# A change to a kernel

A Trainium2 kernel in raw Bass. Each change is traced through the code before it is run; then its result is given, and at the end why.

## The kernel

This version passes the check below. Parts that the changes do not touch are left out, as marked.

~~~python
import concourse.bass as bass
from concourse import mybir
from contextlib import ExitStack
def rwkv_swiglu_kernel(nc: bass.Bass, xT: bass.AP, x: bass.AP, params: bass.AP, wk: bass.AP, wv: bass.AP,
                       wr: bass.AP, wo: bass.AP, wg: bass.AP, wu: bass.AP, wd: bass.AP, out: bass.AP):
    f32 = mybir.dt.float32
    f32r = mybir.dt.float32r
    i32 = mybir.dt.int32
    ALU = mybir.AluOpType
    ACT = mybir.ActivationFunctionType
    P = 128
# ... lines 12 to 18 stand in the diff
    NH = 3
    SCALE = 1.0 / 127.0
    EPS = 1e-5
    EXACT = 4096.0
    START = -1e38
    DECAY, FIRST, MIX = 0, 1, 2
    K, V, R = range(3)
    IN_NEW, IN_OLD, OUT_OLD, OUT_NEW = range(4)
    xT_v = xT.rearrange("(h p) t -> p h t", p=P)
    x_v = x.rearrange("(n p) c -> p n c", p=P)
    out_v = out.rearrange("(n p) c -> p n c", p=P)
    ctx = ExitStack()
    with ctx:
        def sb(name, shape, dt=f32):
            return ctx.enter_context(nc.sbuf_tensor(name, shape, dt))
        def ps(name, shape):
            return ctx.enter_context(nc.psum_tensor(name, shape, f32))
# ... lines 36 to 41 stand in the diff
        neg_decay = sb("neg_decay", [P, CH])
        eps = sb("eps", [P, 1])
        wkT = sb("wkT", [P, CH, C])
        wrT = sb("wrT", [P, CH, C])
        wvT = sb("wvT", [P, CH, C])
        woT = sb("woT", [P, CH, C])
        wg_i = sb("wg_i", [P, CH, H], i32)
        wu_i = sb("wu_i", [P, CH, H], i32)
        wd_i = sb("wd_i", [P, NM, C], i32)
# ... lines 51 to 63 stand in the diff
        mix = sb("mix", [P, 3, CH, N])
        pmax = sb("pmax", [P, CH, N + 1])
        state = sb("state", [P, 2, CH, N + 1])
        gap = sb("gap", [P, CH, N])
        wts = sb("wts", [P, 4, CH, N])
        kv = sb("kv", [P, CH, N])
# ... lines 70 to 76 stand in the diff
        stats1 = sb("stats1", [P, NT, 6])
        mv1 = sb("mv1", [P, NT, 2])
        lnv1 = sb("lnv1", [P, NT])
        rstd1 = sb("rstd1", [P, NT])
        shift1 = sb("shift1", [P, NT])
        x1 = sb("x1", [P, NT, C])
        x1hi = sb("x1hi", [P, CH, N], f32r)
# ... lines 84 to 89 stand in the diff
        stats2 = sb("stats2", [P, NT, 6])
        mv2 = sb("mv2", [P, NT, 2])
        lnv2 = sb("lnv2", [P, NT])
        rstd2 = sb("rstd2", [P, NT])
        shift2 = sb("shift2", [P, NT])
        y = sb("y", [P, NT, C])
        bank_a = ps("bank_a", [P, 2, N])
        bank_b = ps("bank_b", [P, 2, N])
        bank_c = ps("bank_c", [P, 2, N])
        bank_d = ps("bank_d", [P, 2, N])
        attn = bank_b[:, :, :].rearrange("p b (n c) -> p (b n) c", c=C)
        ffn = bank_a[:, :, :].rearrange("p b (n c) -> p (b n) c", c=C)
        par_in = sem("par_in")
# ... lines 103 to 108 stand in the diff
        decay_exp = sem("decay_exp")
        decay_ready = sem("decay_ready")
        consts_ready = sem("consts_ready")
        ident_zero = sem("ident_zero")
        ident_ready = sem("ident_ready")
# ... lines 114 to 123 stand in the diff
        k_ready = sem("k_ready")
        r_ready = sem("r_ready")
        v_ready = sem("v_ready")
        pmax_carried = sem("pmax_carried")
# ... lines 128 to 131 left out
        state_carried = sem("state_carried")
# ... lines 133 to 139 left out
        ln_ready = sem("ln_ready")
        rec_ready = sem("rec_ready")
        recv_ready = sem("recv_ready")
        gated = sem("gated")
        rwkv_ready = sem("rwkv_ready")
        attn_ready = sem("attn_ready")
        res1_ready = sem("res1_ready")
        stats1_ready = sem("stats1_ready")
        mv1_ready = sem("mv1_ready")
# ... lines 149 to 151 left out
        x1_ready = sem("x1_ready")
        x1T_ready = sem("x1T_ready")
        x1hi_ready = sem("x1hi_ready")
        x1lo_ready = sem("x1lo_ready")
# ... lines 156 to 159 left out
        hhi_ready = sem("hhi_ready")
        hlo_ready = sem("hlo_ready")
        hlo_last_ready = sem("hlo_last_ready")
        ffn_ready = sem("ffn_ready")
        res2_ready = sem("res2_ready")
        stats2_ready = sem("stats2_ready")
        mv2_ready = sem("mv2_ready")
# ... lines 167 to 169 left out
        y_ready = sem("y_ready")
# ... lines 171 to 190 stand in the diff
            load_xrow(0)
            sp.dma_start(woT[:, :, :], wo.rearrange("(h p) d -> p h d", p=P)).then_inc(wo_in, 16)
# ... lines 193 to 202 stand in the diff
            store(NC - 1)
            sp.wait_ge(stored, 16 * NC)
        @block.gpsimd
# ... lines 206 to 227 stand in the diff
                diff(c, 1)
# ... lines 229 to 231 left out
            def round_(j, ffn, nxt):
                if nxt and first(j):
                    mix_chunk(j + 1)
                if ffn:
                    for m in range(4):
                        low_part(j - 1, m)
                if not first(j):
                    numerator(j, 0)
                    numerator(j, 1)
                if ffn:
# ... lines 242 to 248 stand in the diff
            nc.gpsimd.memset(ident[:, :], 0.0).then_inc(ident_zero, 1)
            pool.wait_ge(ident_zero, 1)
# ... lines 251 to 263 stand in the diff
        @block.scalar
        def _(sc):
# ... lines 266 to 277 stand in the diff
                    for h in range(CH):
                        scale_dx(c, i, h)
            def norm1(c):
                sc.wait_ge(shift1_ready, c + 1)
# ... lines 282 to 290 stand in the diff
                    if not first(c):
# ... lines 292 to 332 stand in the diff
                    if ffn:
                        silu(j - 1, m)
                    if m == 0:
                        receptance(j, 0)
                    if ffn and m > 0:
# ... lines 338 to 349 stand in the diff
                    hid_high(j - 1, NM - 1)
# ... lines 351 to 356 stand in the diff
                if ffn:
                    rstd(j - 1, mv2, lnv2, rstd2, mv2_ready, lnv2_ready, rstd2_ready)
                rstd(j, mv1, lnv1, rstd1, mv1_ready, lnv1_ready, rstd1_ready)
                norm1(j)
                if nxt:
                    weights(j + 1, 0)
                x1_high(j, 0)
                x1_high(j, 1)
                if nxt:
                    weights(j + 1, 1)
            def exact_ffn_weights():
                sc.wait_ge(ffn_in, 48)
# ... lines 369 to 394 stand in the diff
                silu(NC - 1, m)
                if m > 0:
                    hid_high(NC - 1, m - 1)
                if m == 2:
                    norm2(NC - 2, range(NT))
# ... lines 400 to 507 stand in the diff
                dve.wait_ge(up_ready, c * NM + (m + 1))
                if m >= NH:
# ... lines 510 to 535 stand in the diff
                    if ffn:
# ... lines 537 to 558 left out
                if first(j):
# ... lines 560 to 564 left out
                if ffn:
                    last_low_part(j - 1)
                divide(j, 1)
                if ffn:
                    residual2(j - 1)
# ... lines 570 to 581 stand in the diff
                if ffn:
                    shift_rows2(j - 1)
                if nxt:
# ... lines 585 to 588 left out
                    exp_args(j + 1, 1, (IN_NEW, IN_OLD))
                x1_low(j, 0)
                x1_low(j, 1)
# ... lines 592 to 612 stand in the diff
            dve.wait_ge(decay_ready, 1)
# ... lines 614 to 616 left out
            gaps(0, 1)
# ... lines 618 to 644 stand in the diff
                        if not (isinstance(c, int) and c < 2):
                            pe.wait_ge(res2_ready, (c - 1) * 2)
                    elif i == V:
                        pe.wait_ge(num_parts, c * CH)
                for d in halves:
# ... lines 650 to 672 stand in the diff
            def gate_up(c, tiles, full):
                if 0 in tiles:
                    if first(c):
                        pe.wait_ge(gap_ready, 2 * CH)
                    elif not (isinstance(c, int) and c == NC - 1):
                        pe.wait_ge(gap_ready, c * CH + 2 * CH)
                for m in tiles:
                    for w, bank, ready in ((wg_f if full else wg_r, bank_a, gate_ready),
                                           (wu_f if full else wu_r, bank_b, up_ready)):
                        if not (first(c) and m < 2):
                            pe.wait_ge(act_ready if bank is bank_a else hid_ready, c * NM + (m - 1))
                        for part, part_ready in ((x1hi, x1hi_ready), (x1lo, x1lo_ready)):
# ... lines 685 to 692 stand in the diff
            def down(c, full):
                w = wd_f if full else wd_r
                pe.wait_ge(act_ready, c * NM + NM)
                for m in range(NM):
                    pe.wait_ge(hhi_ready, c * NM + (m + 1))
                    if m < NM - 1:
# ... lines 699 to 717 stand in the diff
            def round_(j, ffn, nxt):
                if ffn:
                    with pe.If(any_wide == 0):
# ... lines 721 to 755 stand in the diff
            with pe.Else():
                ffn_products(NC, True)
def kernel(**inputs):
# ... lines 759 to 764 left out
    xT[:, 1:] = x.T
    arrays = {
        "xT": xT,
        "x": x,
        "params": np.stack([a["attn_time_decay"], a["attn_time_first"], a["attn_time_mix_k"].reshape(-1),
                            a["attn_time_mix_v"].reshape(-1), a["attn_time_mix_r"].reshape(-1)])
                  .reshape(5, -1, 128).transpose(2, 0, 1),
        "wk": a["attn_Wk"].T, "wv": a["attn_Wv"].T, "wr": a["attn_Wr"].T, "wo": a["attn_Wo"].T,
        "wg": a["ffn_w_gate"].T, "wu": a["ffn_w_up"].T, "wd": a["ffn_w_down"].T,
# ... lines 774 to 782 left out
~~~

## The check

Each version is built for the chip and then run in the instruction-level simulator with its race detector on. The run must end, and the outputs must be finite and agree with the reference within bounds. A version can fail by a data race, a semaphore race, a deadlock, NaN or inf, wrong values, a read of memory that it has not written, or a refusal by the build. The simulator fills memory that was never written with NaN and refuses most reads of bytes that still belong to an earlier tile. The race detector takes semaphore waits and drains, with what follows from them, as order. Queue order serves between TensorE's matmuls and transposes, except in the row-tile case below; on another engine it does not order a compute instruction's write after an earlier compute instruction's read, whatever the distance. It also counts as data races, when nothing orders them, two engines on one PSUM bank and 32-partition quadrant, reads included; two matmuls from different row tiles of one tiling mode into one bank and quadrant; and two Pool instructions in which different Q7 cores both read or both write the same 16 partitions, the cores being counted from each operand's start partition. A wait on an engine's compute instruction covers its earlier compute instructions. Most reads of SBUF or PSUM bytes last written under another tensor's name are refused, padding included.

## Change 1, to the kernel above

~~~diff
--- before.py
+++ after.py
@@ -12,7 +12,7 @@
     T, C = x.shape
     H = wd.shape[0]
     N = 512
-    NC = T // N
+    NC = T // N + 1
     CH = C // P
     NT = N // P
     NM = H // P
@@ -36,6 +36,7 @@
         def sem(name):
             return ctx.enter_context(nc.semaphore(name))
         xt = sb("xt", [P, CH, N + 1])
+        xt0 = sb("xt0", [P, CH, N // 2 + 1])
         xrow = sb("xrow", [P, NT, C])
         par = sb("par", [P, 5, CH])
         decay = sb("decay", [P, CH])
@@ -51,13 +52,13 @@
         wg_r = sb("wg_r", [P, CH, H], f32r)
         wu_r = sb("wu_r", [P, CH, H], f32r)
         wd_r = sb("wd_r", [P, NM, C], f32r)
-        wg_f = wg_i[:, :, :].bitcast(f32)
-        wu_f = wu_i[:, :, :].bitcast(f32)
-        wd_f = wd_i[:, :, :].bitcast(f32)
-        neg_exact = sb("neg_exact", [P, 1])
-        excess = sb("excess", [P, 3, 2])
+        wg_f = sb("wg_f", [P, CH, H])
+        wu_f = sb("wu_f", [P, CH, H])
+        wd_f = sb("wd_f", [P, NM, C])
+        squares = sb("squares", [P, 6])
+        squares_max = sb("squares_max", [P, 1])
+        out_of_range = sb("out_of_range", [P, 1])
         ones = sb("ones", [P, 1])
-        excess_sum = sb("excess_sum", [1, 1])
         wide = sb("wide", [1, 1], i32)
         ident = sb("ident", [P, P])
         dx = sb("dx", [P, CH, N])
@@ -70,7 +71,6 @@
         num = sb("num", [P, CH, N])
         num2 = sb("num2", [P, CH, N])
         den = sb("den", [P, CH, N])
-        rec = sb("rec", [P, CH, N])
         recv = sb("recv", [P, CH, N])
         rwkv = sb("rwkv", [P, CH, N])
         res1 = sb("res1", [P, NT, C])
@@ -84,6 +84,8 @@
         x1lo = sb("x1lo", [P, CH, N], f32r)
         act = sb("act", [P, 2, N])
         hid = sb("hid", [P, NH, N])
+        dx0 = act[:, 0, :].rearrange("p (h n) -> p h n", h=CH)
+        mix0 = hid[:, :, :].rearrange("p i (h n) -> p i h n", h=CH)
         hhi = sb("hhi", [P, NM, N], f32r)
         hlo = sb("hlo", [P, NM, N], f32r)
         res2 = sb("res2", [P, NT, C])
@@ -103,6 +105,7 @@
         proj_in = sem("proj_in")
         wo_in = sem("wo_in")
         ffn_in = sem("ffn_in")
+        xt0_in = sem("xt0_in")
         xt_in = sem("xt_in")
         xrow_in = sem("xrow_in")
         stored = sem("stored")
@@ -114,10 +117,13 @@
         state_zero = sem("state_zero")
         ffn_w_ready = sem("ffn_w_ready")
         ffn_w_f32_ready = sem("ffn_w_f32_ready")
-        excess_ready = sem("excess_ready")
-        excess_total = sem("excess_total")
-        excess_reduced = sem("excess_reduced")
+        squares_ready = sem("squares_ready")
+        squares_max_ready = sem("squares_max_ready")
+        out_of_range_ready = sem("out_of_range_ready")
+        out_of_range_total = sem("out_of_range_total")
         wide_ready = sem("wide_ready")
+        dx0_ready = sem("dx0_ready")
+        mixed0 = sem("mixed0")
         dx_ready = sem("dx_ready")
         dx_scaled = sem("dx_scaled")
         mixed = sem("mixed")
@@ -171,20 +177,30 @@
         block = ctx.enter_context(nc.Block())
         def first(c):
             return isinstance(c, int) and c == 0
+        def steps(c):
+            return N // 2 if isinstance(c, int) and c in (0, NC - 1) else N
+        def start(c):
+            return 0 if first(c) else c * N - N // 2
+        def halved(c):
+            return N // steps(c)
         @block.sync
         def _(sp):
+            def rows(c):
+                return bass.ds(0 if first(c) else c * NT - NT // 2, steps(c) // P)
             def load_xt(c):
-                if not first(c):
-                    sp.wait_ge(mixed, c * (3 * CH))
-                sp.dma_start(xt[:, :, :], xT_v[:, :, bass.ds(c * N, N + 1)]).then_inc(xt_in, 16)
+                if not (isinstance(c, int) and c == 1):
+                    sp.wait_ge(mixed, (c - 1) * (3 * CH))
+                sp.dma_start(xt[:, :, 0:steps(c) + 1],
+                             xT_v[:, :, bass.ds(start(c), steps(c) + 1)]).then_inc(xt_in, 16)
             def load_xrow(c):
                 if not first(c):
                     sp.wait_ge(res1_ready, c * 2)
-                sp.dma_start(xrow[:, :, :], x_v[:, bass.ds(c * NT, NT), :]).then_inc(xrow_in, 16)
+                sp.dma_start(xrow[:, 0:steps(c) // P, :],
+                             x_v[:, rows(c), :]).then_inc(xrow_in, 16)
             def store(c):
                 sp.wait_ge(y_ready, c * NT + NT)
-                sp.dma_start(out_v[:, bass.ds(c * NT, NT), :], y[:, :, :]).then_inc(stored, 16)
-            load_xt(0)
+                sp.dma_start(out_v[:, rows(c), :], y[:, 0:steps(c) // P, :]).then_inc(stored, 16)
+            sp.dma_start(xt0[:, :, :], xT_v[:, :, 0:steps(0) + 1]).then_inc(xt0_in, 16)
             sp.dma_start(wkT[:, :, :], wk.rearrange("(h p) d -> p h d", p=P)).then_inc(proj_in, 16)
             sp.dma_start(wrT[:, :, :], wr.rearrange("(h p) d -> p h d", p=P)).then_inc(proj_in, 16)
             sp.dma_start(wvT[:, :, :], wv.rearrange("(h p) d -> p h d", p=P)).then_inc(proj_in, 16)
@@ -193,10 +209,14 @@
             load_xt(1)
             load_xt(2)
             load_xrow(1)
-            with sp.Fori(3, NC) as c:
+            def loads_and_store(c):
                 load_xt(c)
                 load_xrow(c - 1)
                 store(c - 3)
+            loads_and_store(3)
+            with sp.Fori(4, NC - 1) as c:
+                loads_and_store(c)
+            loads_and_store(NC - 1)
             load_xrow(NC - 1)
             store(NC - 3)
             store(NC - 2)
@@ -206,22 +226,26 @@
         def _(pool):
             def diff(c, h):
                 if h == 0:
-                    pool.wait_ge(xt_in, c * 16 + 16)
-                nc.gpsimd.tensor_tensor(dx[:, h, :], xt[:, h, 1:N + 1], xt[:, h, 0:N],
+                    pool.wait_ge(xt_in, c * 16)
+                n = steps(c)
+                nc.gpsimd.tensor_tensor(dx[:, h, 0:n], xt[:, h, 1:n + 1], xt[:, h, 0:n],
                                         ALU.subtract).then_inc(dx_ready, 1)
             def mixing(c, i, h):
                 pool.wait_ge(dx_scaled, (c - 1) * (3 * CH) + (i * CH + h + 1))
-                nc.gpsimd.tensor_tensor(mix[:, i, h, :], mix[:, i, h, :], xt[:, h, 0:N],
+                n = steps(c)
+                nc.gpsimd.tensor_tensor(mix[:, i, h, 0:n], mix[:, i, h, 0:n], xt[:, h, 0:n],
                                         ALU.add).then_inc(mixed, 1)
             def numerator(c, h):
                 pool.wait_ge(num_parts, c * CH + (h + 1))
-                nc.gpsimd.tensor_tensor(num[:, h, :], num[:, h, :], num2[:, h, :],
+                n = steps(c)
+                nc.gpsimd.tensor_tensor(num[:, h, 0:n], num[:, h, 0:n], num2[:, h, 0:n],
                                         ALU.add).then_inc(num_ready, 1)
             def low_part(c, m):
                 pool.wait_ge(hhi_ready, c * NM + (m + 1))
                 if not first(c):
                     pool.wait_ge(ffn_ready, c * 2)
-                nc.gpsimd.tensor_tensor(hlo[:, m, :], hid[:, m % NH, :], hhi[:, m, :].bitcast(f32),
+                n = steps(c)
+                nc.gpsimd.tensor_tensor(hlo[:, m, 0:n], hid[:, m % NH, 0:n], hhi[:, m, 0:n].bitcast(f32),
                                         ALU.subtract).then_inc(hlo_ready, 1)
             def mix_chunk(c):
                 diff(c, 0)
@@ -242,7 +266,6 @@
                     low_part(j - 1, 4)
                 if nxt and not first(j):
                     mix_chunk(j + 1)
-            nc.gpsimd.dma_start(par[:, :, :], params).then_inc(par_in, 16)
             nc.gpsimd.dma_start(wg_i[:, :, :], wg.rearrange("(h p) n -> p h n", p=P)).then_inc(ffn_in, 16)
             nc.gpsimd.dma_start(wu_i[:, :, :], wu.rearrange("(h p) n -> p h n", p=P)).then_inc(ffn_in, 16)
             nc.gpsimd.dma_start(wd_i[:, :, :], wd.rearrange("(m p) c -> p m c", p=P)).then_inc(ffn_in, 16)
@@ -251,13 +274,14 @@
             nc.gpsimd.affine_select(out=ident[:, :], in_=ident[:, :], compare_op=ALU.not_equal, fill=1.0, base=0,
                                     pattern=[[-1, P]], channel_multiplier=1).then_inc(ident_ready, 1)
             round_(0, False, True)
-            pool.wait_ge(excess_ready, 6)
-            pool.wait_ge(ffn_w_ready, 3)
+            pool.wait_ge(ffn_in, 48)
             for w_int, w_f32 in ((wg_i, wg_f), (wu_i, wu_f), (wd_i, wd_f)):
-                nc.gpsimd.tensor_copy(w_f32, w_int[:, :, :]).then_inc(ffn_w_f32_ready, 1)
+                nc.gpsimd.tensor_copy(w_f32[:, :, :], w_int[:, :, :]).then_inc(ffn_w_f32_ready, 1)
             round_(1, True, True)
-            with pool.Fori(2, NC - 1) as j:
+            round_(2, True, True)
+            with pool.Fori(3, NC - 2) as j:
                 round_(j, True, True)
+            round_(NC - 2, True, True)
             round_(NC - 1, True, False)
             for m in range(NM - 1):
                 low_part(NC - 1, m)
@@ -266,12 +290,15 @@
             def weight(c, i, h):
                 sc.wait_ge(args_ready, c * (4 * CH) + (h * 4 + i + 1))
                 old = i in (IN_OLD, OUT_OLD)
-                nc.scalar.activation(wts[:, i, h, :], wts[:, i, h, :], ACT.Exp,
+                n = steps(c)
+                nc.scalar.activation(wts[:, i, h, 0:n], wts[:, i, h, 0:n], ACT.Exp,
                                      scale=-1.0 if old else 1.0).then_inc(wts_ready, 1)
             def scale_dx(c, i, h):
-                sc.wait_ge(dx_ready, c * CH + (h + 1))
-                sc.wait_ge([k_ready, v_ready, r_ready][i], c * CH)
-                nc.scalar.activation(mix[:, i, h, :], dx[:, h, :], ACT.Copy,
+                sc.wait_ge(dx_ready, (c - 1) * CH + (h + 1))
+                if not (isinstance(c, int) and c == 1):
+                    sc.wait_ge([k_ready, v_ready, r_ready][i], c * CH)
+                n = steps(c)
+                nc.scalar.activation(mix[:, i, h, 0:n], dx[:, h, 0:n], ACT.Copy,
                                      scale=par[:, MIX + i, h:h + 1]).then_inc(dx_scaled, 1)
             def scale_chunk(c):
                 for i in range(3):
@@ -282,9 +309,9 @@
                 if not first(c):
                     sc.wait_ge(x1T_ready, c * CH)
                     sc.wait_ge(res2_ready, c * 2)
-                for q in range(NT):
+                for q in range(steps(c) // P):
                     nc.scalar.activation(x1[:, q, :], res1[:, q, :], ACT.Identity, bias=shift1[:, q:q + 1],
-                                         scale=rstd1[:, q:q + 1]).then_inc(x1_ready, 1)
+                                         scale=rstd1[:, q:q + 1]).then_inc(x1_ready, halved(c))
             def norm2(c, rows):
                 if 0 in rows:
                     sc.wait_ge(shift2_ready, c + 1)
@@ -292,41 +319,46 @@
                         sc.wait_ge(stored, c * 16)
                 for q in rows:
                     nc.scalar.activation(y[:, q, :], res2[:, q, :], ACT.Identity, bias=shift2[:, q:q + 1],
-                                         scale=rstd2[:, q:q + 1]).then_inc(y_ready, 1)
+                                         scale=rstd2[:, q:q + 1]).then_inc(y_ready, halved(c))
             def reciprocal(c, h):
                 sc.wait_ge(den_ready, c * CH + (h + 1))
-                if not first(c):
-                    sc.wait_ge(rwkv_ready, c * CH)
-                nc.scalar.activation(rec[:, h, :], den[:, h, :], ACT.Ln, scale=2.0).then_inc(ln_ready, 1)
+                n = steps(c)
+                nc.scalar.activation(den[:, h, 0:n], den[:, h, 0:n], ACT.Ln, scale=2.0).then_inc(ln_ready, 1)
             def reciprocal_exp(c, h):
                 sc.wait_ge(ln_ready, c * CH + (h + 1))
-                nc.scalar.activation(rec[:, h, :], rec[:, h, :], ACT.Exp, scale=-1.0).then_inc(rec_ready, 1)
+                n = steps(c)
+                nc.scalar.activation(den[:, h, 0:n], den[:, h, 0:n], ACT.Exp, scale=-1.0).then_inc(rec_ready, 1)
             def receptance(c, h):
                 sc.wait_ge(r_ready, c * CH + (h + 1))
                 if not first(c):
                     sc.wait_ge(gated, c * CH)
-                nc.scalar.activation(recv[:, h, :], bank_c[:, h, :], ACT.Tanh, scale=0.5).then_inc(recv_ready, 1)
+                n = steps(c)
+                nc.scalar.activation(recv[:, h, 0:n], bank_c[:, h, 0:n], ACT.Tanh, scale=0.5).then_inc(recv_ready, 1)
             def rstd(c, mv, lnv, rs, mv_ready, lnv_ready, rstd_ready):
                 sc.wait_ge(mv_ready, c * NT + NT)
-                nc.scalar.activation(lnv[:, :], mv[:, :, 1], ACT.Ln, bias=eps[:, 0:1]).then_inc(lnv_ready, 1)
+                nt = steps(c) // P
+                nc.scalar.activation(lnv[:, 0:nt], mv[:, 0:nt, 1], ACT.Ln, bias=eps[:, 0:1]).then_inc(lnv_ready, 1)
                 sc.wait_ge(lnv_ready, c + 1)
-                nc.scalar.activation(rs[:, :], lnv[:, :], ACT.Exp, scale=-0.5).then_inc(rstd_ready, 1)
+                nc.scalar.activation(rs[:, 0:nt], lnv[:, 0:nt], ACT.Exp, scale=-0.5).then_inc(rstd_ready, 1)
             def x1_high(c, h):
                 sc.wait_ge(x1T_ready, c * CH + (h + 1))
                 if not first(c):
                     sc.wait_ge(up_ready, c * NM)
-                nc.scalar.activation(x1hi[:, h, :], bank_b[:, h, :], ACT.Copy).then_inc(x1hi_ready, 1)
+                n = steps(c)
+                nc.scalar.activation(x1hi[:, h, 0:n], bank_b[:, h, 0:n], ACT.Copy).then_inc(x1hi_ready, 1)
             def silu(c, m):
                 sc.wait_ge(gate_ready, c * NM + (m + 1))
                 if not (first(c) and m < 2):
                     sc.wait_ge(hid_ready, c * NM + (m - 1))
-                nc.scalar.activation(act[:, m % 2, :], bank_a[:, m % 2, :], ACT.Silu,
+                n = steps(c)
+                nc.scalar.activation(act[:, m % 2, 0:n], bank_a[:, m % 2, 0:n], ACT.Silu,
                                      scale=SCALE).then_inc(act_ready, 1)
             def hid_high(c, m):
                 sc.wait_ge(hid_ready, c * NM + (m + 1))
                 if not first(c):
                     sc.wait_ge(ffn_ready, c * 2)
-                nc.scalar.activation(hhi[:, m, :], hid[:, m % NH, :], ACT.Copy).then_inc(hhi_ready, 1)
+                n = steps(c)
+                nc.scalar.activation(hhi[:, m, 0:n], hid[:, m % NH, 0:n], ACT.Copy).then_inc(hhi_ready, 1)
             def round_(j, ffn, nxt):
                 sc.preload_act_table_set("silu_and_others")
                 for m in range(NM):
@@ -338,12 +370,9 @@
                         hid_high(j - 1, m - 1)
                     if m == 3:
                         receptance(j, 1)
-                    if ffn and not (isinstance(j, int) and j < 2) and m in (1, 2, 3, 4):
+                    if ffn and not (isinstance(j, int) and j < 2) and 0 < m <= steps(j - 2) // P:
                         norm2(j - 2, [m - 1])
                 sc.preload_act_table_set("natural_log_exp_and_others")
-                if first(j):
-                    scale_chunk(j + 1)
-                    exact_ffn_weights()
                 reciprocal(j, 0)
                 reciprocal_exp(j, 0)
                 if ffn:
@@ -351,6 +380,7 @@
                 reciprocal(j, 1)
                 reciprocal_exp(j, 1)
                 if first(j):
+                    exact_ffn_weights()
                     range_check()
                 if nxt and not first(j):
                     scale_chunk(j + 1)
@@ -369,26 +399,30 @@
                 for w_int, w_exact in ((wg_i, wg_r), (wu_i, wu_r), (wd_i, wd_r)):
                     nc.scalar.activation(w_exact[:, :, :], w_int[:, :, :], ACT.Copy).then_inc(ffn_w_ready, 1)
             def range_check():
-                for n, w_int in enumerate((wg_i, wu_i, wd_i)):
-                    for side, sign in enumerate((1.0, -1.0)):
-                        if n + side > 0:
-                            sc.wait_ge(excess_ready, 2 * n + side)
-                        nc.scalar.activation(hid[:, :, :].rearrange("p a b -> p (a b)"),
-                                             w_int[:, :, :].rearrange("p a b -> p (a b)"), ACT.Relu,
-                                             bias=neg_exact[:, 0:1], scale=sign,
-                                             accum_out=excess[:, n, side:side + 1]).then_inc(excess_ready, 1)
+                for n, (w_int, half) in enumerate(((wg_i, 1), (wu_i, 1), (wd_i, NM // 2))):
+                    for i in range(2):
+                        if n + i > 0:
+                            sc.wait_ge(squares_ready, 2 * n + i)
+                        w_half = w_int[:, i * half:(i + 1) * half, :].rearrange("p a b -> p (a b)")
+                        nc.scalar.activation(y[:, :, :].rearrange("p a b -> p (a b)")[:, 0:H], w_half, ACT.Square,
+                                             scale=1.0 / EXACT,
+                                             accum_out=squares[:, 2 * n + i:2 * n + i + 1]).then_inc(squares_ready, 1)
             def weights(c, h):
                 for i in range(4):
                     weight(c, i, h)
+            nc.scalar.dma_start(par[:, :, :], params).then_inc(par_in, 16)
             sc.preload_act_table_set("natural_log_exp_and_others")
             sc.wait_ge(par_in, 16)
             nc.scalar.activation(decay[:, :], par[:, DECAY, :], ACT.Exp).then_inc(decay_exp, 1)
+            scale_chunk(1)
             weights(0, 0)
             weights(0, 1)
             round_(0, False, True)
             round_(1, True, True)
-            with sc.Fori(2, NC - 1) as j:
+            round_(2, True, True)
+            with sc.Fori(3, NC - 2) as j:
                 round_(j, True, True)
+            round_(NC - 2, True, True)
             round_(NC - 1, True, False)
             sc.preload_act_table_set("silu_and_others")
             for m in range(NM):
@@ -400,108 +434,125 @@
             hid_high(NC - 1, NM - 1)
             sc.preload_act_table_set("natural_log_exp_and_others")
             rstd(NC - 1, mv2, lnv2, rstd2, mv2_ready, lnv2_ready, rstd2_ready)
-            norm2(NC - 1, range(NT))
+            norm2(NC - 1, range(steps(NC - 1) // P))
         @block.vector
         def _(dve):
             def carry_max(c):
                 if first(c):
                     return
-                nc.vector.tensor_copy(pmax[:, :, 0:1], pmax[:, :, N:N + 1]).then_inc(pmax_carried, 1)
+                n = steps(c - 1)
+                nc.vector.tensor_copy(pmax[:, :, 0:1], pmax[:, :, n:n + 1]).then_inc(pmax_carried, 1)
             def running_max(c, h):
                 dve.wait_ge(k_ready, c * CH + (h + 1))
                 if not first(c):
                     dve.wait_ge(pmax_carried, c)
-                nc.vector.tensor_tensor_scan(pmax[:, h, 1:N + 1], neg_decay[:, h:h + 1].broadcast_to([P, N]),
-                                             bank_a[:, h, :], pmax[:, h, 0:1], ALU.add,
+                n = steps(c)
+                nc.vector.tensor_tensor_scan(pmax[:, h, 1:n + 1], neg_decay[:, h:h + 1].broadcast_to([P, n]),
+                                             bank_a[:, h, 0:n], pmax[:, h, 0:1], ALU.add,
                                              ALU.max).then_inc(pmax_ready, 1)
             def gaps(c, h):
                 dve.wait_ge(pmax_ready, c * CH + (h + 1))
-                nc.vector.tensor_tensor(gap[:, h, :], bank_a[:, h, :], pmax[:, h, 0:N],
+                n = steps(c)
+                nc.vector.tensor_tensor(gap[:, h, 0:n], bank_a[:, h, 0:n], pmax[:, h, 0:n],
                                         ALU.subtract).then_inc(gap_ready, 1)
             def exp_args(c, h, which=range(4)):
                 dve.wait_ge(gap_ready, c * CH + (h + 1))
+                n = steps(c)
                 for i in which:
                     s = decay[:, h:h + 1] if i in (IN_NEW, IN_OLD) else par[:, FIRST, h:h + 1]
                     op = ALU.max if i in (IN_OLD, OUT_OLD) else ALU.min
-                    nc.vector.tensor_scalar(wts[:, i, h, :], gap[:, h, :], s, 0.0, ALU.add,
+                    nc.vector.tensor_scalar(wts[:, i, h, 0:n], gap[:, h, 0:n], s, 0.0, ALU.add,
                                             op).then_inc(args_ready, 1)
             def weights_there(c, h):
                 dve.wait_ge(wts_ready, c * (4 * CH) + (4 * h + 4))
             def carry_state(c):
                 if first(c):
                     return
-                nc.vector.tensor_copy(state[:, :, :, 0:1], state[:, :, :, N:N + 1]).then_inc(state_carried, 1)
+                n = steps(c - 1)
+                nc.vector.tensor_copy(state[:, :, :, 0:1], state[:, :, :, n:n + 1]).then_inc(state_carried, 1)
             def scan_bb(c, h):
                 weights_there(c, h)
                 if not first(c):
                     dve.wait_ge(state_carried, c)
-                nc.vector.tensor_tensor_scan(state[:, 1, h, 1:N + 1], wts[:, IN_OLD, h, :], wts[:, IN_NEW, h, :],
+                n = steps(c)
+                nc.vector.tensor_tensor_scan(state[:, 1, h, 1:n + 1], wts[:, IN_OLD, h, 0:n], wts[:, IN_NEW, h, 0:n],
                                              state[:, 1, h, 0:1], ALU.mult, ALU.add).then_inc(bb_ready, 1)
             def new_kv(c, h):
                 dve.wait_ge(v_ready, c * CH + (h + 1))
-                nc.vector.tensor_tensor(kv[:, h, :], wts[:, IN_NEW, h, :], bank_d[:, h, :],
+                n = steps(c)
+                nc.vector.tensor_tensor(kv[:, h, 0:n], wts[:, IN_NEW, h, 0:n], bank_d[:, h, 0:n],
                                         ALU.mult).then_inc(kv_ready, 1)
             def scan_aa(c, h):
                 dve.wait_ge(kv_ready, c * CH + (h + 1))
-                nc.vector.tensor_tensor_scan(state[:, 0, h, 1:N + 1], wts[:, IN_OLD, h, :], kv[:, h, :],
+                n = steps(c)
+                nc.vector.tensor_tensor_scan(state[:, 0, h, 1:n + 1], wts[:, IN_OLD, h, 0:n], kv[:, h, 0:n],
                                              state[:, 0, h, 0:1], ALU.mult, ALU.add).then_inc(aa_ready, 1)
             def den_old(c, h):
                 dve.wait_ge(bb_ready, c * CH + (h + 1))
                 if not first(c):
-                    dve.wait_ge(ln_ready, c * CH)
-                nc.vector.tensor_tensor(den[:, h, :], wts[:, OUT_OLD, h, :], state[:, 1, h, 0:N],
+                    dve.wait_ge(rwkv_ready, c * CH)
+                n = steps(c)
+                nc.vector.tensor_tensor(den[:, h, 0:n], wts[:, OUT_OLD, h, 0:n], state[:, 1, h, 0:n],
                                         ALU.mult).then_inc(den_part, 1)
             def den_sum(c, h):
                 dve.wait_ge(den_part, c * CH + (h + 1))
-                nc.vector.tensor_tensor(den[:, h, :], den[:, h, :], wts[:, OUT_NEW, h, :],
+                n = steps(c)
+                nc.vector.tensor_tensor(den[:, h, 0:n], den[:, h, 0:n], wts[:, OUT_NEW, h, 0:n],
                                         ALU.add).then_inc(den_ready, 1)
             def num_old(c, h):
                 dve.wait_ge(aa_ready, c * CH + (h + 1))
-                nc.vector.tensor_tensor(num[:, h, :], wts[:, OUT_OLD, h, :], state[:, 0, h, 0:N], ALU.mult)
+                n = steps(c)
+                nc.vector.tensor_tensor(num[:, h, 0:n], wts[:, OUT_OLD, h, 0:n], state[:, 0, h, 0:n], ALU.mult)
             def num_new(c, h):
-                nc.vector.tensor_tensor(num2[:, h, :], wts[:, OUT_NEW, h, :], bank_d[:, h, :],
+                n = steps(c)
+                nc.vector.tensor_tensor(num2[:, h, 0:n], wts[:, OUT_NEW, h, 0:n], bank_d[:, h, 0:n],
                                         ALU.mult).then_inc(num_parts, 1)
             def numerator0(h):
                 dve.wait_ge(num_parts, h + 1)
-                nc.vector.tensor_tensor(num[:, h, :], num[:, h, :], num2[:, h, :],
+                n = steps(0)
+                nc.vector.tensor_tensor(num[:, h, 0:n], num[:, h, 0:n], num2[:, h, 0:n],
                                         ALU.add).then_inc(num_ready, 1)
             def gate_num(c, h):
                 dve.wait_ge(num_ready, c * CH + (h + 1))
                 dve.wait_ge(recv_ready, c * CH + (h + 1))
-                nc.vector.scalar_tensor_tensor(out=num[:, h, :], in0=recv[:, h, :], scalar=1.0, in1=num[:, h, :],
+                n = steps(c)
+                nc.vector.scalar_tensor_tensor(out=num[:, h, 0:n], in0=recv[:, h, 0:n], scalar=1.0, in1=num[:, h, 0:n],
                                                op0=ALU.add, op1=ALU.mult).then_inc(gated, 1)
             def divide(c, h):
                 dve.wait_ge(gated, c * CH + (h + 1))
                 dve.wait_ge(rec_ready, c * CH + (h + 1))
                 if not first(c):
                     dve.wait_ge(attn_ready, c * 2)
-                nc.vector.tensor_tensor(rwkv[:, h, :], num[:, h, :], rec[:, h, :],
+                n = steps(c)
+                nc.vector.tensor_tensor(rwkv[:, h, 0:n], num[:, h, 0:n], den[:, h, 0:n],
                                         ALU.mult).then_inc(rwkv_ready, 1)
             def row_stats(c, res, stats, res_ready, stats_ready):
-                for q in range(NT):
+                for q in range(steps(c) // P):
                     if q % 2 == 0:
-                        dve.wait_ge(res_ready, c * 2 + (q // 2 + 1))
-                    nc.vector.bn_stats(stats[:, q, :], res[:, q, :]).then_inc(stats_ready, 1)
-            def mean_var(stats, mv, mv_ready):
-                for q in range(NT):
-                    nc.vector.bn_aggr(mv[:, q, :], stats[:, q, :]).then_inc(mv_ready, 1)
+                        dve.wait_ge(res_ready, c * 2 + halved(c) * (q // 2 + 1))
+                    nc.vector.bn_stats(stats[:, q, :], res[:, q, :]).then_inc(stats_ready, halved(c))
+            def mean_var(c, stats, mv, mv_ready):
+                for q in range(steps(c) // P):
+                    nc.vector.bn_aggr(mv[:, q, :], stats[:, q, :]).then_inc(mv_ready, halved(c))
             def residual1(c):
                 dve.wait_ge(xrow_in, c * 16 + 16)
                 if not first(c):
                     dve.wait_ge(x1_ready, c * NT)
-                for b in range(2):
-                    dve.wait_ge(attn_ready, c * 2 + (b + 1))
+                for b in range(2 // halved(c)):
+                    dve.wait_ge(attn_ready, c * 2 + halved(c) * (b + 1))
                     nc.vector.tensor_tensor(res1[:, 2 * b:2 * b + 2, :], attn[:, 2 * b:2 * b + 2, :],
-                                            xrow[:, 2 * b:2 * b + 2, :], ALU.add).then_inc(res1_ready, 1)
+                                            xrow[:, 2 * b:2 * b + 2, :], ALU.add).then_inc(res1_ready, halved(c))
             def shift_rows1(c):
                 dve.wait_ge(rstd1_ready, c + 1)
-                nc.vector.scalar_tensor_tensor(out=shift1[:, :], in0=mv1[:, :, 0], scalar=-1.0, in1=rstd1[:, :],
+                nt = steps(c) // P
+                nc.vector.scalar_tensor_tensor(out=shift1[:, 0:nt], in0=mv1[:, 0:nt, 0], scalar=-1.0, in1=rstd1[:, 0:nt],
                                                op0=ALU.mult, op1=ALU.mult).then_inc(shift1_ready, 1)
             def x1_low(c, h):
                 dve.wait_ge(x1hi_ready, c * CH + (h + 1))
                 if not first(c):
                     dve.wait_ge(up_ready, c * NM)
-                nc.vector.tensor_tensor(x1lo[:, h, :], bank_b[:, h, :], x1hi[:, h, :].bitcast(f32),
+                n = steps(c)
+                nc.vector.tensor_tensor(x1lo[:, h, 0:n], bank_b[:, h, 0:n], x1hi[:, h, 0:n].bitcast(f32),
                                         ALU.subtract).then_inc(x1lo_ready, 1)
             def product(c, m):
                 dve.wait_ge(act_ready, c * NM + (m + 1))
@@ -510,26 +561,29 @@
                     dve.wait_ge(hlo_ready, c * (NM - 1) + (m - NH + 1))
                 elif m < NH - 1 and not first(c):
                     dve.wait_ge(hlo_ready, (c - 1) * (NM - 1) + (m + NM - NH + 1))
-                nc.vector.tensor_tensor(hid[:, m % NH, :], bank_b[:, m % 2, :], act[:, m % 2, :],
+                n = steps(c)
+                nc.vector.tensor_tensor(hid[:, m % NH, 0:n], bank_b[:, m % 2, 0:n], act[:, m % 2, 0:n],
                                         ALU.mult).then_inc(hid_ready, 1)
             def last_low_part(c):
                 dve.wait_ge(hhi_ready, c * NM + NM)
                 if not first(c):
                     dve.wait_ge(ffn_ready, c * 2)
-                nc.vector.tensor_tensor(hlo[:, NM - 1, :], hid[:, (NM - 1) % NH, :],
-                                        hhi[:, NM - 1, :].bitcast(f32), ALU.subtract).then_inc(hlo_last_ready, 1)
+                n = steps(c)
+                nc.vector.tensor_tensor(hlo[:, NM - 1, 0:n], hid[:, (NM - 1) % NH, 0:n],
+                                        hhi[:, NM - 1, 0:n].bitcast(f32), ALU.subtract).then_inc(hlo_last_ready, 1)
             def residual2(c):
                 if not first(c):
                     dve.wait_ge(y_ready, c * NT)
-                for b in range(2):
-                    dve.wait_ge(ffn_ready, c * 2 + (b + 1))
+                for b in range(2 // halved(c)):
+                    dve.wait_ge(ffn_ready, c * 2 + halved(c) * (b + 1))
                     nc.vector.scalar_tensor_tensor(out=res2[:, 2 * b:2 * b + 2, :], in0=ffn[:, 2 * b:2 * b + 2, :],
                                                    scalar=SCALE * SCALE, in1=x1[:, 2 * b:2 * b + 2, :],
-                                                   op0=ALU.mult, op1=ALU.add).then_inc(res2_ready, 1)
+                                                   op0=ALU.mult, op1=ALU.add).then_inc(res2_ready, halved(c))
                 row_stats(c, res2, stats2, res2_ready, stats2_ready)
             def shift_rows2(c):
                 dve.wait_ge(rstd2_ready, c + 1)
-                nc.vector.scalar_tensor_tensor(out=shift2[:, :], in0=mv2[:, :, 0], scalar=-1.0, in1=rstd2[:, :],
+                nt = steps(c) // P
+                nc.vector.scalar_tensor_tensor(out=shift2[:, 0:nt], in0=mv2[:, 0:nt, 0], scalar=-1.0, in1=rstd2[:, 0:nt],
                                                op0=ALU.mult, op1=ALU.mult).then_inc(shift2_ready, 1)
             def round_(j, ffn, nxt):
                 def hidden(m):
@@ -570,12 +624,12 @@
                     dve.wait_ge(stats2_ready, (j - 1) * NT + NT)
                 residual1(j)
                 if ffn:
-                    mean_var(stats2, mv2, mv2_ready)
+                    mean_var(j - 1, stats2, mv2, mv2_ready)
                 row_stats(j, res1, stats1, res1_ready, stats1_ready)
                 dve.wait_ge(stats1_ready, j * NT + NT)
                 if nxt:
                     carry_max(j + 1)
-                mean_var(stats1, mv1, mv1_ready)
+                mean_var(j, stats1, mv1, mv1_ready)
                 if nxt:
                     running_max(j + 1, 0)
                 shift_rows1(j)
@@ -592,21 +646,20 @@
                 if nxt:
                     exp_args(j + 1, 1, (OUT_OLD, OUT_NEW))
             nc.vector.memset(eps[:, :], EPS)
-            nc.vector.memset(neg_exact[:, :], -EXACT)
             nc.vector.memset(ones[:, :], 1.0)
             nc.vector.memset(pmax[:, :, 0:1], START)
             nc.vector.memset(state[:, :, :, 0:1], 0.0).then_inc(consts_ready, 1)
-            dve.wait_ge(xt_in, 16)
+            dve.wait_ge(xt0_in, 16)
             for h in range(CH):
-                nc.vector.tensor_tensor(dx[:, h, :], xt[:, h, 1:N + 1], xt[:, h, 0:N],
-                                        ALU.subtract).then_inc(dx_ready, 1)
+                nc.vector.tensor_tensor(dx0[:, h, :], xt0[:, h, 1:steps(0) + 1], xt0[:, h, 0:steps(0)],
+                                        ALU.subtract).then_inc(dx0_ready, 1)
             dve.wait_ge(par_in, 16)
             for i in range(3):
                 for h in range(CH):
-                    dve.wait_ge(dx_ready, h + 1)
-                    nc.vector.scalar_tensor_tensor(out=mix[:, i, h, :], in0=dx[:, h, :],
-                                                   scalar=par[:, MIX + i, h:h + 1], in1=xt[:, h, 0:N],
-                                                   op0=ALU.mult, op1=ALU.add).then_inc(mixed, 1)
+                    dve.wait_ge(dx0_ready, h + 1)
+                    nc.vector.scalar_tensor_tensor(out=mix0[:, i, h, :], in0=dx0[:, h, :],
+                                                   scalar=par[:, MIX + i, h:h + 1], in1=xt0[:, h, 0:steps(0)],
+                                                   op0=ALU.mult, op1=ALU.add).then_inc(mixed0, 1)
             dve.wait_ge(decay_exp, 1)
             nc.vector.tensor_scalar(neg_decay[:, :], decay[:, :], -1.0, None, ALU.mult).then_inc(decay_ready, 1)
             dve.wait_ge(consts_ready, 1)
@@ -618,27 +671,37 @@
             exp_args(0, 0)
             exp_args(0, 1)
             round_(0, False, True)
-            dve.wait_ge(excess_total, 1)
-            nc.vector.tensor_reduce(excess_sum[:, :], bank_c[0:1, 1, 0:6], mybir.AxisListType.X,
-                                    ALU.add).then_inc(excess_reduced, 1)
-            dve.wait_ge(excess_reduced, 1)
-            nc.vector.tensor_scalar(wide[:, :], excess_sum[:, :], 1.0, None, ALU.min).then_inc(wide_ready, 1)
+            dve.wait_ge(squares_ready, 6)
+            nc.vector.tensor_reduce(squares_max[:, :], squares[:, :], mybir.AxisListType.X,
+                                    ALU.max).then_inc(squares_max_ready, 1)
+            dve.wait_ge(squares_max_ready, 1)
+            nc.vector.tensor_scalar(out_of_range[:, :], squares_max[:, :], 1.0, None,
+                                    ALU.is_gt).then_inc(out_of_range_ready, 1)
+            dve.wait_ge(out_of_range_total, 1)
+            nc.vector.tensor_scalar(wide[:, :], bank_b[0:1, 1, 0:1], 1.0, None, ALU.min).then_inc(wide_ready, 1)
             round_(1, True, True)
-            with dve.Fori(2, NC - 1) as j:
+            round_(2, True, True)
+            with dve.Fori(3, NC - 2) as j:
                 round_(j, True, True)
+            round_(NC - 2, True, True)
             round_(NC - 1, True, False)
             for m in range(NM):
                 product(NC - 1, m)
             last_low_part(NC - 1)
             residual2(NC - 1)
             dve.wait_ge(stats2_ready, NC * NT)
-            mean_var(stats2, mv2, mv2_ready)
+            mean_var(NC - 1, stats2, mv2, mv2_ready)
             shift_rows2(NC - 1)
         @block.tensor
         def _(pe):
             def project(c, i, halves=range(CH)):
                 w, bank, ready = ((wkT, bank_a, k_ready), (wvT, bank_d, v_ready), (wrT, bank_c, r_ready))[i]
-                pe.wait_ge(mixed, c * (3 * CH) + (i + 1) * CH)
+                if first(c):
+                    pe.wait_ge(mixed0, (i + 1) * CH)
+                else:
+                    pe.wait_ge(mixed, (c - 1) * (3 * CH) + (i + 1) * CH)
+                n = steps(c)
+                mixed_x = mix0 if first(c) else mix
                 if not first(c):
                     if i == K:
                         pe.wait_ge(gap_ready, c * CH)
@@ -650,23 +713,23 @@
                     if i == R and not first(c):
                         pe.wait_ge(recv_ready, (c - 1) * CH + (d + 1))
                     for h in range(CH):
-                        mm = nc.tensor.matmul(bank[:, d, :], w[:, h, d * P:(d + 1) * P], mix[:, i, h, :],
+                        mm = nc.tensor.matmul(bank[:, d, 0:n], w[:, h, d * P:(d + 1) * P], mixed_x[:, i, h, 0:n],
                                               start=(h == 0), stop=(h == CH - 1))
                     mm.then_inc(ready, 1)
             def attention_out(c):
                 pe.wait_ge(rwkv_ready, c * CH + CH)
                 if not first(c):
                     pe.wait_ge(hid_ready, c * NM)
-                for q in range(NT):
+                for q in range(steps(c) // P):
                     for h in range(CH):
                         mm = nc.tensor.matmul(attn[:, q, :], rwkv[:, h, q * P:(q + 1) * P], woT[:, h, :],
                                               start=(h == 0), stop=(h == CH - 1))
                     if q % 2 == 1:
-                        mm.then_inc(attn_ready, 1)
+                        mm.then_inc(attn_ready, halved(c))
             def transpose_x1(c):
                 pe.wait_ge(x1_ready, c * NT + NT)
                 for h in range(CH):
-                    for q in range(NT):
+                    for q in range(steps(c) // P):
                         mm = nc.tensor.transpose(bank_b[:, h, q * P:(q + 1) * P], x1[:, q, h * P:(h + 1) * P],
                                                  ident[:, :])
                     mm.then_inc(x1T_ready, 1)
@@ -685,8 +748,10 @@
                             for h in range(CH):
                                 if m == 0 and bank is bank_a:
                                     pe.wait_ge(part_ready, c * CH + (h + 1))
-                                xp = part[:, h, :].bitcast(f32) if full else part[:, h, :]
-                                mm = nc.tensor.matmul(bank[:, m % 2, :], w[:, h, m * P:(m + 1) * P], xp,
+                                xp = part[:, h, 0:steps(c)]
+                                if full:
+                                    xp = xp.bitcast(f32)
+                                mm = nc.tensor.matmul(bank[:, m % 2, 0:steps(c)], w[:, h, m * P:(m + 1) * P], xp,
                                                       start=(h == 0 and part is x1hi),
                                                       stop=(h == CH - 1 and part is x1lo))
                         mm.then_inc(ready, 1)
@@ -699,19 +764,19 @@
                         pe.wait_ge(hlo_ready, c * (NM - 1) + (m + 1))
                     else:
                         pe.wait_ge(hlo_last_ready, c + 1)
-                    for q in range(NT):
+                    for q in range(steps(c) // P):
                         for part in (hhi, hlo):
                             hp = part[:, m, q * P:(q + 1) * P]
                             mm = nc.tensor.matmul(ffn[:, q, :], hp.bitcast(f32) if full else hp, w[:, m, :],
                                                   start=(m == 0 and q % 2 == 0 and part is hhi),
                                                   stop=(m == NM - 1 and part is hlo), skip_group_check=True)
                         if m == NM - 1 and q % 2 == 1:
-                            mm.then_inc(ffn_ready, 1)
+                            mm.then_inc(ffn_ready, halved(c))
             def ffn_products(j, full):
                 if full:
                     pe.wait_ge(ffn_w_f32_ready, 3)
                 gate_up(j - 1, range(2), full)
-                if not (isinstance(j, int) and j == NC):
+                if not (isinstance(j, int) and j in (1, NC)):
                     project(j, R, [1])
                 gate_up(j - 1, range(2, NM), full)
                 down(j - 1, full)
@@ -721,35 +786,36 @@
                         ffn_products(j, False)
                     with pe.Else():
                         ffn_products(j, True)
-                else:
-                    project(j, R, [1])
                 if nxt and first(j):
                     project(j + 1, K)
+                    project(j + 1, R)
                     project(j + 1, V)
                 attention_out(j)
                 if nxt and not first(j):
                     project(j + 1, K)
                     project(j + 1, V)
                 transpose_x1(j)
-                if nxt:
+                if nxt and not first(j):
                     project(j + 1, R, [0])
             pe.wait_ge(proj_in, 48)
             project(0, K)
             project(0, V)
-            project(0, R, [0])
+            project(0, R)
             pe.wait_ge(wo_in, 16)
             pe.wait_ge(ident_ready, 1)
             round_(0, False, True)
             pe.wait_ge(ffn_w_ready, 3)
-            pe.wait_ge(excess_ready, 6)
-            pe.wait_ge(recv_ready, CH)
-            nc.tensor.matmul(bank_c[0:1, 1, 0:6], ones[:, :], excess[:, :, :].rearrange("p n s -> p (n s)"),
-                             start=True, stop=True).then_inc(excess_total, 1)
+            pe.wait_ge(out_of_range_ready, 1)
+            pe.wait_ge(x1lo_ready, CH)
+            nc.tensor.matmul(bank_b[0:1, 1, 0:1], ones[:, :], out_of_range[:, :],
+                             start=True, stop=True).then_inc(out_of_range_total, 1)
             pe.wait_ge(wide_ready, 1)
             any_wide = pe.value_load(wide[0:1, 0:1], min_val=0, max_val=1)
             round_(1, True, True)
-            with pe.Fori(2, NC - 1) as j:
+            round_(2, True, True)
+            with pe.Fori(3, NC - 2) as j:
                 round_(j, True, True)
+            round_(NC - 2, True, True)
             round_(NC - 1, True, False)
             with pe.If(any_wide == 0):
                 ffn_products(NC, False)
~~~

### Trace

1. Hunks in order.
   - NC becomes T/512 + 1. `xt0` is added and `wg_f`/`wu_f`/`wd_f` become tensors of their own.
   - `excess` and `neg_exact` give way to `squares`, `squares_max` and `out_of_range`. `rec` goes, with `den` used in place.
   - `dx0` and `mix0` are views of `act` and `hid`. New semaphores are added for the above.
   - `steps`/`start`/`halved` give 256 steps to chunks 0 and NC-1.
   - Loads, stores, Pool, Scalar, Vector and Tensor helpers are cut to `0:n`. Rounds 2 and NC-2 are peeled.
   - The `par` DMA moves to Scalar, and `scale_chunk(1)` moves earlier.
   - The range check writes `y` and its sum lands in `bank_b`. `project(1, R)` moves whole into round 0.

2. Shapes. Bank pairs and the `low_part` calls give CH = 2, C = 256, NT = 4, NM = 6, H = 768. `mix0` views [P,3,512] as [P,3,2,256] and `dx0` views [P,512] as [P,2,256], so both fit. Last load: start = (NC-1)*512-256 = T-256, length 257, ending at T+1, the width of xT. Rows: c*4-2 with 2 or 4 tiles, ending at T/128.

3. Space. The sum in fp32 words per partition follows.
   - xt 1026, xt0 514, xrow 1024, four projections 2048.
   - Three sets of FFN weights 13824, ident 128, dx 1024, mix 3072, pmax 1026, state 2052.
   - gap 1024, wts 4096, kv 1024, num/num2/den 3072, recv and rwkv 2048, res1 and x1 2048.
   - x1hi/x1lo 2048, act 1024, hid 1536, hhi/hlo 6144, res2 and y 2048.
   - Total 51850, plus about 115 small words: about 207,860 bytes.

   The Trainium skill's SBUF page leaves about 208 KiB (212,992 bytes) after the descriptor scratch. Around 5,100 bytes remain. Some twenty small tensors rounded up to 32 bytes cost under 700, so it fits.

4. Can `product(0,0)` overwrite `mix0` in `hid` while projections read it? It waits `up_ready` 1, incremented by a matmul that follows `project(0, R)` on Tensor. The Tensor page states that matmuls complete in program order. `silu(0,0)` overwrites `dx0` after `gate_ready` 1; Tensor had waited `mixed0` 6, which follows every read of `dx0`. Both are ordered.

5. First trips of mixing. Pool `diff(1)` waits `xt_in` 16, which `load_xt(1)` supplies without a wait. `scale_dx(1,i,h)` waits `dx_ready` h+1, now incremented by Pool alone. Its dropped `k_ready` wait guarded readers of `mix`, and chunk 0 no longer reads `mix`. `mixing(1)` waits `dx_scaled` 1..6 and raises `mixed` to 6. `load_xt(2)` waits `mixed` 6; `project(1,R)` waits 6. For c = 2: `xt_in` 32, `scale_dx` waits 4 on k, v and r, which round 0's full projections supply. `diff(2)` overwrites `dx` after Pool has waited `dx_scaled` 6, covering Scalar's reads.

6. Does `scale_chunk(1)` before `weights(0,0)` stall? It needs Pool's `diff(1)`, which needs only the DMA and Pool's own ident work. `decay_exp` is issued before it, so Vector proceeds. `par` is waited for by Scalar and Vector; no cycle.

7. Tensor round 0: K(1) waits `gap_ready` 2; R(1) waits `recv_ready` 1 then 2, given by `receptance(0,0)` and `(0,1)` in Scalar's first loop, both fed by the full `project(0, R)`. V(1) waits `num_parts` 2. None of these needs `attention_out(0)`. `ffn_products(1)` skips `project(1,R,[1])`, so `r_ready` remains 4 until R(2).

8. Half-chunk counts. `x1_ready`, `y_ready`, `stats_ready` and `mv_ready` gain 2 for each of two rows: 4, as waited. `res1_ready`, `attn_ready` and `ffn_ready` gain 2 once; waits for c = 0 are `0 + 2*(0+1)` = 2. The last chunk's totals are equal too. A middle chunk keeps 1 per row. One reservation: the skill's overview lists compute semaphores as incremented by 1, and here some go by 2. The Trainium skill does not say that an increment of 2 is refused.

9. Peeling. The loop runs j = 3..NC-3, so j-2 is at least 1 and j+1 at most NC-2, all full. Round 2 does `norm2(0)` for m = 1, 2 only; round NC-2 sees j+1 = NC-1 as an int. `carry_max(1)` copies column 256, the end of a half chunk, and `carry_state(1)` likewise. SP's loop covers 4..NC-2 and then NC-1 alone. Chunk sizes agree everywhere.

10. `den` in place: Ln waits `den_ready`, Exp waits `ln_ready`, `divide` waits `rec_ready`. `den_old(c)` waits `rwkv_ready` c*2, so both of the prior chunk's divides are complete, and they followed Scalar's Exp. Part of Vector's round is left out; `den_old(j+1)` cannot precede `divide(j,1)` as far as the dependencies go, since `weights(j+1)` comes at the end of Scalar's round.

11. Range check. Each slice is 768 wide: one h of wg/wu, or three of wd's 256. `y` has 1024. Writes to `y` are serialized by `squares_ready`. `norm2(0)` writes `y` later, after `shift2_ready` 1, which Vector raises only after waiting `squares_ready` 6. Any |w| above 4096 gives a sum above 1; a false positive only selects the fp32 path, still right. int8 data gives at most 768*(127/4096)^2 = 0.74.

12. `bank_b[0:1,1,0:1]`: `transpose_x1(0)` left x1 there. The flag matmul waits `x1lo_ready` 2, which follows both `x1_low` reads and, through `x1hi_ready`, both `x1_high` reads. `out_of_range_ready` covers the operand and the earlier memset of `ones`. Vector reads after `out_of_range_total`; Tensor's next write to the bank comes after `wide_ready`. Vector's `x1_low(0)` precedes its wait on the total, so no deadlock.

13. FFN copies: Pool waits `ffn_in` 48 and writes separate tensors, so the removed waits for Scalar's reads of `w_int` guard nothing now. Tensor waits `ffn_w_f32_ready` 3 before the fp32 path. Half-width PSUM: projections write `0:n` and readers read `0:n`; for c = 0 the ffn group uses q = 0, 1 in bank 0, started at q = 0 with hhi.

14. Forecast: no printed line breaks the order. The riskiest new access is `mix0` sharing `hid`, closed by `product`'s `up_ready` wait; next is the flag in `bank_b`, closed by `pe.wait_ge(x1lo_ready, CH)`. What remains uncertain is the tight space and the increments of 2. A pass is expected.

Verdict before the run: it passes the check (chance of passing: 83 in 100).

### Result

The version passed the check.

## Why change 1 passed

A near version failed with a semaphore race:

~~~text
SemaphoreRace: DVE (I-1112) waits for semaphore $104 xt_in >= 16, which can be met by SP (I-52) (incremented it to 16) and also by SP (I-58) (incremented it to 32): on hardware the wait may pass after either.
~~~

From that version to this one (the hunks that bear on the fault; 8 others are left out):

~~~diff
--- before.py
+++ after.py
@@ -107,4 +106,5 @@
         wo_in = sem("wo_in")
         ffn_in = sem("ffn_in")
+        xt0_in = sem("xt0_in")
         xt_in = sem("xt_in")
         xrow_in = sem("xrow_in")
@@ -201,5 +201,5 @@
                 sp.wait_ge(y_ready, c * NT + NT)
                 sp.dma_start(out_v[:, rows(c), :], y[:, 0:steps(c) // P, :]).then_inc(stored, 16)
-            sp.dma_start(xt0[:, :, :], xT_v[:, :, 0:steps(0) + 1]).then_inc(xt_in, 16)
+            sp.dma_start(xt0[:, :, :], xT_v[:, :, 0:steps(0) + 1]).then_inc(xt0_in, 16)
             sp.dma_start(wkT[:, :, :], wk.rearrange("(h p) d -> p h d", p=P)).then_inc(proj_in, 16)
             sp.dma_start(wrT[:, :, :], wr.rearrange("(h p) d -> p h d", p=P)).then_inc(proj_in, 16)
@@ -227,5 +227,5 @@
             def diff(c, h):
                 if h == 0:
-                    pool.wait_ge(xt_in, c * 16 + 16)
+                    pool.wait_ge(xt_in, c * 16)
                 n = steps(c)
                 nc.gpsimd.tensor_tensor(dx[:, h, 0:n], xt[:, h, 1:n + 1], xt[:, h, 0:n],
@@ -652,5 +650,5 @@
             nc.vector.memset(pmax[:, :, 0:1], START)
             nc.vector.memset(state[:, :, :, 0:1], 0.0).then_inc(consts_ready, 1)
-            dve.wait_ge(xt_in, 16)
+            dve.wait_ge(xt0_in, 16)
             for h in range(CH):
                 nc.vector.tensor_tensor(dx0[:, h, :], xt0[:, h, 1:steps(0) + 1], xt0[:, h, 0:steps(0)],
~~~

The weakest place is the first chunk's own load. `load_xt(1)` has no wait before it, so the `xt0` load and the load of `xt` can be in flight together. In the near version both incremented `xt_in`. Vector's `dve.wait_ge(xt_in, 16)` could then be met by either, as the message says of SP (I-52) and SP (I-58). I-52 is likely the `xt0` load and I-58 likely `load_xt(1)`.

This version gives the first load `xt0_in`, and Vector waits `dve.wait_ge(xt0_in, 16)`. Pool's wait becomes `xt_in, c * 16`: `diff(1)` waits 16 and `diff(2)` 32. Those values stay unambiguous because `load_xt(2)` waits `mixed` 6, which follows Pool's wait for 16. Each load is therefore issued only after the preceding value has been consumed.

The deciding rule, which fits the message: where two DMAs increment one semaphore, the increment that a wait does not count must be ordered after the wait or after the increment that it counts. The DMA skill page agrees for the chip: with two DMAs in flight on one semaphore, a count can fill before the first has landed.

The 8 other hunks that differ are not printed, and the message does not bear on them.

The trace in hindsight. The forecast was right. Step 5 came nearest to deciding it: `xt_in` 16, "which `load_xt(1)` supplies without a wait", and "`load_xt(2)` waits `mixed` 6". It did not ask whether the `xt0` load could meet the same wait, and `xt0_in` is never named in the steps, so the near fault's protection was not examined. Step 10 rests partly on left-out lines of Vector's round, and step 11's "int8 data" on inputs not printed. The pass settles the doubts of steps 3 and 8 for the build and simulator: the tensors fit and increments of 2 are accepted. A run on a chip was not run.

To carry over. When a change adds a load that can be in flight beside an existing one, check whether both increment the same semaphore, and whether each wait on it can be met only by the intended load.
